# Gather throttling in the Pool block: overlapping the waits between half-tiles of indirect loads

A Trainium2 kernel in raw Bass, reviewed for correctness before it was run.

## The reference

~~~python
import numpy as np
import jax
import jax.numpy as jnp
def _softmax(x, axis=-1):
    return jax.nn.softmax(x, axis=axis)
def _gelu(x):
    return jax.nn.gelu(x, approximate=True)
def _silu(x):
    return jax.nn.silu(x)
def _sigmoid(x):
    return jax.nn.sigmoid(x)
def _layernorm(x, axis=-1, eps=1e-05):
    m = jnp.mean(x, axis=axis, keepdims=True)
    v = jnp.var(x, axis=axis, keepdims=True)
    return (x - m) / jnp.sqrt(v + eps)
def _scatter_add(tgt, idx, src, axis=0):
    return tgt.at[idx].add(src)
def _segment_sum(src, seg, n):
    return jax.ops.segment_sum(src, seg, n)
kernel_name = 'mk_dlrm_tower_d1_rec_r8_b513ad'
def setup_inputs(seed: int=0):
    np.random.seed(seed)
    _w = jnp.asarray
    def _rec_inputs():
        import jax
        import jax.numpy as jnp
        _tk = jax.random.key(seed)
        dense_ctx = jax.random.normal(jax.random.fold_in(_tk, 190), (2048, 16), jnp.float32)
        ids = jnp.stack([jax.random.randint(jax.random.fold_in(_tk, 200 + f), (2048,), 0, v, jnp.int32) for f, v in enumerate([125000, 125000, 125000, 1000, 1000, 1250, 1250, 12500, 1250, 12500, 1250, 1250, 1250, 1250, 1000, 1000, 12500, 12500, 12500, 1000, 1250, 1250, 12500, 1250, 1250, 1000, 12500, 1250, 1250, 1000, 1000, 1000, 1000, 1000, 1250, 1250, 1000, 1000, 1250, 1000])], axis=1)
        tbl_0 = 0.05 * jax.random.normal(jax.random.fold_in(_tk, 500 + 0), (125000, 64), jnp.float32)
        tbl_1 = 0.05 * jax.random.normal(jax.random.fold_in(_tk, 500 + 1), (125000, 64), jnp.float32)
        tbl_2 = 0.05 * jax.random.normal(jax.random.fold_in(_tk, 500 + 2), (125000, 64), jnp.float32)
        tbl_3 = 0.05 * jax.random.normal(jax.random.fold_in(_tk, 500 + 3), (1000, 64), jnp.float32)
        tbl_4 = 0.05 * jax.random.normal(jax.random.fold_in(_tk, 500 + 4), (1000, 64), jnp.float32)
        tbl_5 = 0.05 * jax.random.normal(jax.random.fold_in(_tk, 500 + 5), (1250, 64), jnp.float32)
        tbl_6 = 0.05 * jax.random.normal(jax.random.fold_in(_tk, 500 + 6), (1250, 64), jnp.float32)
        tbl_7 = 0.05 * jax.random.normal(jax.random.fold_in(_tk, 500 + 7), (12500, 64), jnp.float32)
        tbl_8 = 0.05 * jax.random.normal(jax.random.fold_in(_tk, 500 + 8), (1250, 64), jnp.float32)
        tbl_9 = 0.05 * jax.random.normal(jax.random.fold_in(_tk, 500 + 9), (12500, 64), jnp.float32)
        tbl_10 = 0.05 * jax.random.normal(jax.random.fold_in(_tk, 500 + 10), (1250, 64), jnp.float32)
        tbl_11 = 0.05 * jax.random.normal(jax.random.fold_in(_tk, 500 + 11), (1250, 64), jnp.float32)
        tbl_12 = 0.05 * jax.random.normal(jax.random.fold_in(_tk, 500 + 12), (1250, 64), jnp.float32)
        tbl_13 = 0.05 * jax.random.normal(jax.random.fold_in(_tk, 500 + 13), (1250, 64), jnp.float32)
        tbl_14 = 0.05 * jax.random.normal(jax.random.fold_in(_tk, 500 + 14), (1000, 64), jnp.float32)
        tbl_15 = 0.05 * jax.random.normal(jax.random.fold_in(_tk, 500 + 15), (1000, 64), jnp.float32)
        tbl_16 = 0.05 * jax.random.normal(jax.random.fold_in(_tk, 500 + 16), (12500, 64), jnp.float32)
        tbl_17 = 0.05 * jax.random.normal(jax.random.fold_in(_tk, 500 + 17), (12500, 64), jnp.float32)
        tbl_18 = 0.05 * jax.random.normal(jax.random.fold_in(_tk, 500 + 18), (12500, 64), jnp.float32)
        tbl_19 = 0.05 * jax.random.normal(jax.random.fold_in(_tk, 500 + 19), (1000, 64), jnp.float32)
        tbl_20 = 0.05 * jax.random.normal(jax.random.fold_in(_tk, 500 + 20), (1250, 64), jnp.float32)
        tbl_21 = 0.05 * jax.random.normal(jax.random.fold_in(_tk, 500 + 21), (1250, 64), jnp.float32)
        tbl_22 = 0.05 * jax.random.normal(jax.random.fold_in(_tk, 500 + 22), (12500, 64), jnp.float32)
        tbl_23 = 0.05 * jax.random.normal(jax.random.fold_in(_tk, 500 + 23), (1250, 64), jnp.float32)
        tbl_24 = 0.05 * jax.random.normal(jax.random.fold_in(_tk, 500 + 24), (1250, 64), jnp.float32)
        tbl_25 = 0.05 * jax.random.normal(jax.random.fold_in(_tk, 500 + 25), (1000, 64), jnp.float32)
        tbl_26 = 0.05 * jax.random.normal(jax.random.fold_in(_tk, 500 + 26), (12500, 64), jnp.float32)
        tbl_27 = 0.05 * jax.random.normal(jax.random.fold_in(_tk, 500 + 27), (1250, 64), jnp.float32)
        tbl_28 = 0.05 * jax.random.normal(jax.random.fold_in(_tk, 500 + 28), (1250, 64), jnp.float32)
        tbl_29 = 0.05 * jax.random.normal(jax.random.fold_in(_tk, 500 + 29), (1000, 64), jnp.float32)
        tbl_30 = 0.05 * jax.random.normal(jax.random.fold_in(_tk, 500 + 30), (1000, 64), jnp.float32)
        tbl_31 = 0.05 * jax.random.normal(jax.random.fold_in(_tk, 500 + 31), (1000, 64), jnp.float32)
        tbl_32 = 0.05 * jax.random.normal(jax.random.fold_in(_tk, 500 + 32), (1000, 64), jnp.float32)
        tbl_33 = 0.05 * jax.random.normal(jax.random.fold_in(_tk, 500 + 33), (1000, 64), jnp.float32)
        tbl_34 = 0.05 * jax.random.normal(jax.random.fold_in(_tk, 500 + 34), (1250, 64), jnp.float32)
        tbl_35 = 0.05 * jax.random.normal(jax.random.fold_in(_tk, 500 + 35), (1250, 64), jnp.float32)
        tbl_36 = 0.05 * jax.random.normal(jax.random.fold_in(_tk, 500 + 36), (1000, 64), jnp.float32)
        tbl_37 = 0.05 * jax.random.normal(jax.random.fold_in(_tk, 500 + 37), (1000, 64), jnp.float32)
        tbl_38 = 0.05 * jax.random.normal(jax.random.fold_in(_tk, 500 + 38), (1250, 64), jnp.float32)
        tbl_39 = 0.05 * jax.random.normal(jax.random.fold_in(_tk, 500 + 39), (1000, 64), jnp.float32)
        _rk = jax.random.fold_in(_tk, 7)
        W_top1 = 0.0354441 * jax.random.normal(jax.random.fold_in(_tk, 801), (796, 512), jnp.float32)
        W_top2 = 0.0441942 * jax.random.normal(jax.random.fold_in(_tk, 802), (512, 256), jnp.float32)
        W_top3 = 0.0625 * jax.random.normal(jax.random.fold_in(_tk, 803), (256, 1), jnp.float32)
        b_top1 = jnp.zeros((512,), jnp.float32)
        b_top2 = jnp.zeros((256,), jnp.float32)
        return (dense_ctx, ids, tbl_0, tbl_1, tbl_2, tbl_3, tbl_4, tbl_5, tbl_6, tbl_7, tbl_8, tbl_9, tbl_10, tbl_11, tbl_12, tbl_13, tbl_14, tbl_15, tbl_16, tbl_17, tbl_18, tbl_19, tbl_20, tbl_21, tbl_22, tbl_23, tbl_24, tbl_25, tbl_26, tbl_27, tbl_28, tbl_29, tbl_30, tbl_31, tbl_32, tbl_33, tbl_34, tbl_35, tbl_36, tbl_37, tbl_38, tbl_39, W_top1, b_top1, W_top2, b_top2, W_top3)
    dense_ctx, ids, tbl_0, tbl_1, tbl_2, tbl_3, tbl_4, tbl_5, tbl_6, tbl_7, tbl_8, tbl_9, tbl_10, tbl_11, tbl_12, tbl_13, tbl_14, tbl_15, tbl_16, tbl_17, tbl_18, tbl_19, tbl_20, tbl_21, tbl_22, tbl_23, tbl_24, tbl_25, tbl_26, tbl_27, tbl_28, tbl_29, tbl_30, tbl_31, tbl_32, tbl_33, tbl_34, tbl_35, tbl_36, tbl_37, tbl_38, tbl_39, W_top1, b_top1, W_top2, b_top2, W_top3 = _rec_inputs()
    def _L0_rec_setup():
        import jax, jax.numpy as jnp
        import numpy as np
        B, N, E = (1024, 40, 64)
        P = N * (N - 1) // 2
        def _pair_indices(n):
            row, col = ([], [])
            for i in range(n - 1):
                for j in range(i + 1, n):
                    row.append(i)
                    col.append(j)
            return (np.asarray(row), np.asarray(col))
        key = jax.random.key(seed)
        k1, k2 = jax.random.split(key)
        inputs = jax.random.normal(k1, (B, N, E), dtype=jnp.float32)
        std = float(np.sqrt(2.0 / (E + E)))
        param = jax.random.normal(k2, (E, P, E), dtype=jnp.float32) * std
        return {'inputs': inputs, 'param': param}
    _L0_rec_all = _L0_rec_setup()
    _L0_rec_in = {k: v for k, v in _L0_rec_all.items() if k in ('param',)}
    del _L0_rec_all
    return {'dense_ctx': dense_ctx, 'ids': ids, 'tbl_0': tbl_0, 'tbl_1': tbl_1, 'tbl_2': tbl_2, 'tbl_3': tbl_3, 'tbl_4': tbl_4, 'tbl_5': tbl_5, 'tbl_6': tbl_6, 'tbl_7': tbl_7, 'tbl_8': tbl_8, 'tbl_9': tbl_9, 'tbl_10': tbl_10, 'tbl_11': tbl_11, 'tbl_12': tbl_12, 'tbl_13': tbl_13, 'tbl_14': tbl_14, 'tbl_15': tbl_15, 'tbl_16': tbl_16, 'tbl_17': tbl_17, 'tbl_18': tbl_18, 'tbl_19': tbl_19, 'tbl_20': tbl_20, 'tbl_21': tbl_21, 'tbl_22': tbl_22, 'tbl_23': tbl_23, 'tbl_24': tbl_24, 'tbl_25': tbl_25, 'tbl_26': tbl_26, 'tbl_27': tbl_27, 'tbl_28': tbl_28, 'tbl_29': tbl_29, 'tbl_30': tbl_30, 'tbl_31': tbl_31, 'tbl_32': tbl_32, 'tbl_33': tbl_33, 'tbl_34': tbl_34, 'tbl_35': tbl_35, 'tbl_36': tbl_36, 'tbl_37': tbl_37, 'tbl_38': tbl_38, 'tbl_39': tbl_39, 'W_top1': W_top1, 'b_top1': b_top1, 'W_top2': W_top2, 'b_top2': b_top2, 'W_top3': W_top3, 'L0_rec_param': _L0_rec_in['param']}
def reference(dense_ctx, ids, tbl_0, tbl_1, tbl_2, tbl_3, tbl_4, tbl_5, tbl_6, tbl_7, tbl_8, tbl_9, tbl_10, tbl_11, tbl_12, tbl_13, tbl_14, tbl_15, tbl_16, tbl_17, tbl_18, tbl_19, tbl_20, tbl_21, tbl_22, tbl_23, tbl_24, tbl_25, tbl_26, tbl_27, tbl_28, tbl_29, tbl_30, tbl_31, tbl_32, tbl_33, tbl_34, tbl_35, tbl_36, tbl_37, tbl_38, tbl_39, W_top1, b_top1, W_top2, b_top2, W_top3, L0_rec_param):
    import jax
    import jax.numpy as jnp
    def _L0_rec_ref(inputs, param):
        import jax, jax.numpy as jnp
        import numpy as np
        B, N, E = (1024, 40, 64)
        P = N * (N - 1) // 2
        def _pair_indices(n):
            row, col = ([], [])
            for i in range(n - 1):
                for j in range(i + 1, n):
                    row.append(i)
                    col.append(j)
            return (np.asarray(row), np.asarray(col))
        n = inputs.shape[1]
        rowidx, colidx = _pair_indices(n)
        p = inputs[:, rowidx]
        q = inputs[:, colidx]
        out = jnp.einsum('bie,fie,bif->bi', p, param, q)
        return out[:, None, :]
    e = jnp.stack([tbl_0[ids[:, 0]], tbl_1[ids[:, 1]], tbl_2[ids[:, 2]], tbl_3[ids[:, 3]], tbl_4[ids[:, 4]], tbl_5[ids[:, 5]], tbl_6[ids[:, 6]], tbl_7[ids[:, 7]], tbl_8[ids[:, 8]], tbl_9[ids[:, 9]], tbl_10[ids[:, 10]], tbl_11[ids[:, 11]], tbl_12[ids[:, 12]], tbl_13[ids[:, 13]], tbl_14[ids[:, 14]], tbl_15[ids[:, 15]], tbl_16[ids[:, 16]], tbl_17[ids[:, 17]], tbl_18[ids[:, 18]], tbl_19[ids[:, 19]], tbl_20[ids[:, 20]], tbl_21[ids[:, 21]], tbl_22[ids[:, 22]], tbl_23[ids[:, 23]], tbl_24[ids[:, 24]], tbl_25[ids[:, 25]], tbl_26[ids[:, 26]], tbl_27[ids[:, 27]], tbl_28[ids[:, 28]], tbl_29[ids[:, 29]], tbl_30[ids[:, 30]], tbl_31[ids[:, 31]], tbl_32[ids[:, 32]], tbl_33[ids[:, 33]], tbl_34[ids[:, 34]], tbl_35[ids[:, 35]], tbl_36[ids[:, 36]], tbl_37[ids[:, 37]], tbl_38[ids[:, 38]], tbl_39[ids[:, 39]]], axis=1)
    z = _L0_rec_ref(e, L0_rec_param)
    z = z.reshape(z.shape[0], -1)
    h = jnp.concatenate([z, dense_ctx], axis=1)
    h = jnp.maximum(h @ W_top1 + b_top1, 0.0)
    h = jnp.maximum(h @ W_top2 + b_top2, 0.0)
    y = h @ W_top3
    return y
_drawn_inputs = setup_inputs
def setup_inputs(seed=0):
    import zlib
    import numpy as np
    out = dict(_drawn_inputs(seed))
    spreads = {'b_top1': (0.0, 0.1), 'b_top2': (0.0, 0.1)}
    factors = {}
    for name, (base, spread) in spreads.items():
        noise = np.random.default_rng([zlib.crc32(name.encode()), seed]).standard_normal(out[name].shape)
        drawn = base * np.exp(spread * noise) if base else spread * noise
        out[name] = jnp.asarray(drawn.astype(out[name].dtype))
    for name, factor in factors.items():
        out[name] = (out[name] * factor).astype(out[name].dtype)
    return out
~~~

## The kernel before

This version passed the check below.

~~~python
from contextlib import ExitStack
import concourse.bass as bass
from concourse import mybir
F32 = mybir.dt.float32
I32 = mybir.dt.int32
ALU = mybir.AluOpType
ACT = mybir.ActivationFunctionType
P = 128
E = 64
FIELDS = 40
BATCH = 2048
DENSE = 16
H1, H2 = 512, 256
TILES = FIELDS // 2
NB = 512
CHUNKS = BATCH // NB
BT = NB // P
UNITS = [(m, k) for m in range(TILES) for k in range(m + 1)]
NU = len(UNITS)
BLOCKS = [(u, jj, k == m) for u, (m, k) in enumerate(UNITS) for jj in ((0, 1) if k < m else (1,))]
NBLK = len(BLOCKS)
BLOCKS_OF = [[b for b, (v, _, _) in enumerate(BLOCKS) if v == u] for u in range(NU)]
ALL_UNITS = CHUNKS * NU
ALL_TILES = CHUNKS * TILES
LAST_ROW = NU - TILES
IDX = FIELDS * BT
PIECE = 15
NPIECE = NU // PIECE
PW = PIECE * P
W_SLOTS = 3
G_SLOTS = 8
RING = 7
PROD_SLOTS = 12
LAG = 3
SUMS = 16
COLS = 4
GROUPS = NBLK // SUMS
Z_FIRST = [0, 4, 8, 12, 16, 20, 23, 25]
ZT = len(Z_FIRST) - 1
Z_SLOTS = ZT + 2
DENSE_TILE = 5
DENSE_AT = (24, 56)
DENSE_PART = 8
HEAD_TILES = 4
TOWER_ROW = 7
KH1, KH2 = H1 // P, H2 // P
STEPS = KH1 + KH2 + 1
def pair(i, j):
    return i * FIELDS - i * (i + 1) // 2 + j - i - 1
def first_unit(m):
    return m * (m + 1) // 2
def z_tile_of(g):
    return max(t for t in range(ZT) if Z_FIRST[t] <= g)
def z_row(b):
    t = z_tile_of(b // SUMS)
    v = b - Z_FIRST[t] * SUMS
    return t, 32 * (v % COLS) + 2 * (v // COLS)
def prep_at(tile):
    c, m = divmod(tile, TILES)
    if c == 0 and m < HEAD_TILES + 1:
        return first_unit(m)
    if c == 0 and m < 10:
        return first_unit(m) - 2
    if m < HEAD_TILES:
        return (c - 1) * NU + LAST_ROW + 6 + 3 * m
    return c * NU + first_unit(m - 1) + 1
def group_at(group):
    c, g = divmod(group, GROUPS)
    return c * NU + BLOCKS[SUMS * g + SUMS - 1][0] + LAG
def groups_before(unit):
    c, u = divmod(unit, NU)
    return c * GROUPS + BLOCKS_OF[u][-1] // SUMS + 1
def step_at(c, s):
    return (c + 1) * NU + first_unit(TOWER_ROW + s) + 4
TILES_AT = {}
for _t in range(ALL_TILES):
    TILES_AT.setdefault(prep_at(_t), []).append(_t)
STEPS_AT = {step_at(_c, _s): (_c, _s) for _c in range(CHUNKS - 1) for _s in range(STEPS)}
def bank_plan():
    takers = []
    for unit in range(ALL_UNITS):
        takers += [("tile", t) for t in TILES_AT.get(unit, ())]
        if unit in STEPS_AT:
            c, s = STEPS_AT[unit]
            takers.append(("step", c * STEPS + s))
        takers += [("unit", unit)] * len(BLOCKS_OF[unit % NU])
    takers += [("step", (CHUNKS - 1) * STEPS + s) for s in range(STEPS)]
    banks, before, owner = {}, {}, [None] * RING
    for i, taker in enumerate(takers):
        banks.setdefault(taker, []).append(i % RING)
        before.setdefault(taker, []).append(owner[i % RING])
        owner[i % RING] = taker
    return banks, before
BANKS, BEFORE = bank_plan()
def bilinear_tower(nc, tables, idx, dense_t, weights, w1z, b1c, w2p, b2c, w3c, out):
    with ExitStack() as ctx:
        def sb(name, shape, dt=F32):
            return ctx.enter_context(nc.sbuf_tensor(name, shape, dt))
        def ps(name, shape):
            return ctx.enter_context(nc.psum_tensor(name, shape, F32))
        def sem(name):
            return ctx.enter_context(nc.semaphore(name))
        idx_all = sb("idx_all", [P, CHUNKS * IDX], I32)
        rows = sb("rows", [P, G_SLOTS, BT, 2 * E])
        e_t = sb("e_t", [P, TILES, NB])
        w = sb("w", [P, W_SLOTS, PW])
        prod = sb("prod", [P, PROD_SLOTS, 2, NB])
        z_t = sb("z_t", [P, Z_SLOTS, NB])
        w1 = sb("w1", [P, ZT * H1])
        w2 = sb("w2", [P, KH1, H2])
        w3 = sb("w3", [P, KH2])
        b1 = sb("b1", [P, KH1])
        b2 = sb("b2", [P, KH2])
        h1 = sb("h1", [P, KH1, NB])
        h2 = sb("h2", [P, KH2, NB])
        ident = sb("ident", [P, P])
        strip = sb("strip", [P, 62])
        y = h1[0:1, 0, :]
        ring = ps("ring", [P, RING, NB])
        z_ps = ps("z_ps", [P, NB])
        consts = sem("consts")
        strip_written = sem("strip_written")
        idx_in = sem("idx_in")
        mlp_in = sem("mlp_in")
        gathered = [sem(f"gathered{i}") for i in range(G_SLOTS)]
        w_in = [sem(f"w_in{i}") for i in range(W_SLOTS)]
        dense_in = sem("dense_in")
        transposed = sem("transposed")
        e_ready = sem("e_ready")
        t_ready = sem("t_ready")
        t_free = sem("t_free")
        summed = sem("summed")
        z_copied = sem("z_copied")
        step_ps = sem("step_ps")
        step_done = sem("step_done")
        y_out = sem("y_out")
        block = ctx.enter_context(nc.Block())
        @block.sync
        def _(sp):
            def load(piece):
                slot, n = piece % W_SLOTS, piece % NPIECE
                sp.dma_start(w[:, slot, :], weights[:, n * PW:(n + 1) * PW]).then_inc(w_in[slot], 16)
            sp.dma_start(idx_all[:, :IDX], idx[:, :IDX]).then_inc(idx_in, 16)
            load(0)
            sp.wait_ge(transposed, 1)
            sp.dma_start(idx_all[:, IDX:], idx[:, IDX:]).then_inc(idx_in, 16)
            for piece in range(1, W_SLOTS):
                load(piece)
            for dst, src in ((b1[:, :], b1c), (b2[:, :], b2c), (w3[:, :], w3c), (w2[:, :, :], w2p), (w1[:, :], w1z)):
                sp.dma_start(dst, src).then_inc(mlp_in, 16)
            for piece in range(W_SLOTS, CHUNKS * NPIECE):
                sp.wait_ge(t_ready, (piece - W_SLOTS + 1) * PIECE)
                load(piece)
        @block.gpsimd
        def _(pool):
            nc.gpsimd.memset(ident[:, :], 0.0).then_inc(consts, 1)
            pool.wait_ge(consts, 1)
            nc.gpsimd.affine_select(out=ident[:, :], in_=ident[:, :], compare_op=ALU.not_equal, fill=1.0,
                                    base=0, pattern=[[-1, P]], channel_multiplier=1).then_inc(consts, 1)
            pool.wait_ge(idx_in, 16)
            for tile in range(ALL_TILES):
                c, m = divmod(tile, TILES)
                slot = tile % G_SLOTS
                if tile == TILES:
                    pool.wait_ge(idx_in, 32)
                if tile >= G_SLOTS:
                    pool.wait_ge(transposed, tile - G_SLOTS + 1)
                for f in range(2):
                    for t in range(BT):
                        col = c * IDX + (m * 2 + f) * BT + t
                        nc.gpsimd.indirect_dma_start(
                            out=rows[:, slot, t, E * f:E * f + E], out_offset=None, in_=tables[m * 2 + f],
                            in_offset=bass.IndirectOffsetOnAxis(ap=idx_all[:, col:col + 1], axis=0),
                        ).then_inc(gathered[slot], 16)
                    if tile > 0 or f > 0:
                        pool.wait_ge(gathered[slot], 16 * (BT * (f + 1) + 2 * BT * (tile // G_SLOTS)))
        @block.scalar
        def _(act):
            def prepare(tile):
                c, m = divmod(tile, TILES)
                act.wait_ge(transposed, tile + 1)
                if c > 0:
                    act.wait_ge(t_free, (c - 1) * NU + LAST_ROW + m + 1)
                nc.scalar.activation(e_t[:, m, :], ring[:, BANKS["tile", tile][0], :], ACT.Copy).then_inc(e_ready, 1)
            def copy_z(c, t):
                slot = (c * ZT + t) % Z_SLOTS
                act.wait_ge(summed, c * GROUPS + Z_FIRST[t + 1])
                nc.scalar.activation(z_t[:, slot, :], z_ps[:, :], ACT.Copy).then_inc(z_copied, 1)
                if t == DENSE_TILE:
                    act.wait_ge(z_copied, c * ZT + t + 1)
                    for part, row in enumerate(DENSE_AT):
                        act.dma_start(z_t[row:row + DENSE_PART, slot, :],
                                      dense_t[DENSE_PART * part:DENSE_PART * part + DENSE_PART,
                                              c * NB:c * NB + NB]).then_inc(dense_in, 16)
            def finish_step(c, s):
                src = ring[:, BANKS["step", c * STEPS + s][0], :]
                act.wait_ge(step_ps, c * STEPS + s + 1)
                if s < KH1:
                    if s == 0 and c > 0:
                        act.wait_ge(y_out, 16 * c)
                    nc.scalar.activation(h1[:, s, :], src, ACT.Relu, bias=b1[:, s:s + 1]).then_inc(step_done, 1)
                elif s < KH1 + KH2:
                    h = s - KH1
                    nc.scalar.activation(h2[:, h, :], src, ACT.Relu, bias=b2[:, h:h + 1]).then_inc(step_done, 1)
                else:
                    nc.scalar.activation(y, src[0:1, :], ACT.Copy).then_inc(step_done, 1)
                    act.wait_ge(step_done, (c + 1) * STEPS)
                    act.dma_start(out[:, c * NB:c * NB + NB], y).then_inc(y_out, 16)
            mlp_waited = False
            for unit in range(ALL_UNITS + LAG + 1):
                c, u = divmod(unit, NU)
                for tile in TILES_AT.get(unit, ()):
                    prepare(tile)
                if 0 < c < CHUNKS:
                    if not mlp_waited:
                        act.wait_ge(mlp_in, 5 * 16)
                        mlp_waited = True
                    if unit in STEPS_AT:
                        finish_step(*STEPS_AT[unit])
                for done in (c - 1, c):
                    for t in range(ZT):
                        if 0 <= done < CHUNKS and group_at(done * GROUPS + Z_FIRST[t + 1] - 1) == unit:
                            if (done, t) != (CHUNKS - 1, ZT - 1):
                                copy_z(done, t)
            c = CHUNKS - 1
            copy_z(c, ZT - 1)
            for s in range(STEPS):
                finish_step(c, s)
            act.wait_ge(y_out, 16 * CHUNKS)
        @block.vector
        def _(dve):
            nc.vector.memset(strip[:, :], 0.0).then_inc(strip_written, 1)
            dve.wait_ge(strip_written, 1)
            nc.vector.memset(strip[0:E, 30:31], 1.0).then_inc(strip_written, 1)
            nc.vector.memset(strip[E:P, 31:32], 1.0).then_inc(strip_written, 1)
            for unit in range(ALL_UNITS):
                c, u = divmod(unit, NU)
                m, k = UNITS[u]
                dve.wait_ge(t_ready, unit + 1)
                if unit >= PROD_SLOTS:
                    dve.wait_ge(summed, groups_before(unit - PROD_SLOTS))
                dst, banks = prod[:, unit % PROD_SLOTS, :, :], BANKS["unit", unit]
                if k == m:
                    nc.vector.tensor_tensor(dst[:, 1, :], ring[:, banks[0], :], e_t[:, k, :],
                                            ALU.mult).then_inc(t_free, 1)
                elif banks[1] == banks[0] + 1:
                    nc.vector.tensor_tensor(dst, ring[:, banks[0]:banks[0] + 2, :],
                                            e_t[:, k, :].unsqueeze(1).broadcast_to([P, 2, NB]),
                                            ALU.mult).then_inc(t_free, 1)
                else:
                    nc.vector.tensor_tensor(dst[:, 0, :], ring[:, banks[0], :], e_t[:, k, :], ALU.mult)
                    nc.vector.tensor_tensor(dst[:, 1, :], ring[:, banks[1], :], e_t[:, k, :],
                                            ALU.mult).then_inc(t_free, 1)
        @block.tensor
        def _(pe):
            pe.wait_ge(consts, 2)
            pe.wait_ge(strip_written, 3)
            def take_bank(taker, i=0):
                before = BEFORE[taker][i]
                if before is not None and before not in BEFORE[taker][:i]:
                    kind, n = before
                    pe.wait_ge({"unit": t_free, "tile": e_ready, "step": step_done}[kind], n + 1)
                return ring[:, BANKS[taker][i], :]
            def transpose_tile(tile):
                slot = tile % G_SLOTS
                pe.wait_ge(gathered[slot], (tile // G_SLOTS + 1) * 2 * BT * 16)
                dst = take_bank(("tile", tile))
                for t in range(BT):
                    last = nc.tensor.transpose(dst[:, P * t:P * t + P], rows[:, slot, t, :], ident[:, :])
                last.then_inc(transposed, 1)
            def bilinear(unit):
                c, u = divmod(unit, NU)
                m, k = UNITS[u]
                piece = unit // PIECE
                slot, o = piece % W_SLOTS, unit % PIECE * P
                if k == 0:
                    pe.wait_ge(e_ready, c * TILES + m + 1)
                if unit % PIECE == 0:
                    pe.wait_ge(w_in[slot], 16 * (piece // W_SLOTS + 1))
                for i, jj in enumerate((0, 1) if k < m else (1,)):
                    field = slice(E * jj, E * jj + E)
                    last = nc.tensor.matmul(take_bank(("unit", unit), i), w[field, slot, o:o + P], e_t[field, m, :],
                                            start=True, stop=True)
                last.then_inc(t_ready, 1)
            def sum_group(group):
                c, g = divmod(group, GROUPS)
                t = z_tile_of(g)
                if g == Z_FIRST[t] and c * ZT + t > 0:
                    pe.wait_ge(z_copied, c * ZT + t)
                pe.wait_ge(t_free, group_at(group) - LAG + 1)
                for b in range(SUMS * g, SUMS * g + SUMS):
                    u, jj, _ = BLOCKS[b]
                    v = b - Z_FIRST[t] * SUMS
                    col, r = v % COLS, v // COLS
                    last = nc.tensor.matmul(z_ps[32 * col:32 * col + 32, :], strip[:, 30 - 2 * r:62 - 2 * r],
                                            prod[:, (c * NU + u) % PROD_SLOTS, jj, :], start=r == 0,
                                            stop=b + COLS >= Z_FIRST[t + 1] * SUMS)
                last.then_inc(summed, 1)
            def layer1(c, h, t, dst):
                return nc.tensor.matmul(dst, w1[:, t * H1 + P * h:t * H1 + P * h + P],
                                        z_t[:, (c * ZT + t) % Z_SLOTS, :], start=t == 0, stop=t == ZT - 1)
            def layer2(h, k, dst):
                return nc.tensor.matmul(dst, w2[:, k, P * h:P * h + P], h1[:, k, :], start=k == 0, stop=k == KH1 - 1)
            def layer3(k, dst):
                return nc.tensor.matmul(dst, w3[:, k:k + 1], h2[:, k, :], start=k == 0, stop=k == KH2 - 1)
            def tower_step(c, s):
                dst = take_bank(("step", c * STEPS + s))
                if s < KH1:
                    if s == 0:
                        pe.wait_ge(mlp_in, 5 * 16)
                        pe.wait_ge(z_copied, (c + 1) * ZT)
                        pe.wait_ge(dense_in, (c + 1) * 32)
                    for t in range(ZT):
                        last = layer1(c, s, t, dst)
                elif s < KH1 + KH2:
                    pe.wait_ge(step_done, c * STEPS + KH1)
                    for k in range(KH1):
                        last = layer2(s - KH1, k, dst)
                else:
                    pe.wait_ge(step_done, c * STEPS + KH1 + KH2)
                    for k in range(KH2):
                        last = layer3(k, dst[0:1, :])
                last.then_inc(step_ps, 1)
            group = 0
            for unit in range(ALL_UNITS):
                c = unit // NU
                for tile in TILES_AT.get(unit, ()):
                    transpose_tile(tile)
                if unit in STEPS_AT:
                    tower_step(*STEPS_AT[unit])
                bilinear(unit)
                while group < CHUNKS * GROUPS and group_at(group) <= unit:
                    sum_group(group)
                    group += 1
            c = CHUNKS - 1
            first = take_bank(("step", c * STEPS))
            pe.wait_ge(z_copied, c * ZT + ZT - 1)
            pe.wait_ge(dense_in, (c + 1) * 32)
            for t in range(ZT - 1):
                layer1(c, 0, t, first)
            while group < CHUNKS * GROUPS:
                sum_group(group)
                group += 1
            banks = [first] + [take_bank(("step", c * STEPS + s)) for s in range(1, KH1)]
            for s in range(1, KH1):
                for t in range(ZT - 1):
                    layer1(c, s, t, banks[s])
            pe.wait_ge(z_copied, (c + 1) * ZT)
            for s in range(KH1):
                layer1(c, s, ZT - 1, banks[s]).then_inc(step_ps, 1)
            banks = [take_bank(("step", c * STEPS + s)) for s in range(KH1, STEPS)]
            for k in range(KH1):
                pe.wait_ge(step_done, c * STEPS + k + 1)
                for h in range(KH2):
                    last = layer2(h, k, banks[h])
                    if k == KH1 - 1:
                        last.then_inc(step_ps, 1)
            for k in range(KH2):
                pe.wait_ge(step_done, c * STEPS + KH1 + k + 1)
                last = layer3(k, banks[KH2][0:1, :])
            last.then_inc(step_ps, 1)
def kernel(**inputs):
    import numpy as np
    import concourse.bacc as bacc
    from concourse.bass_utils import run_bass_kernel_spmd
    tables = [np.ascontiguousarray(inputs[f"tbl_{f}"]) for f in range(FIELDS)]
    ids = np.asarray(inputs["ids"]).reshape(CHUNKS, BT, P, FIELDS)
    idx = np.ascontiguousarray(ids.transpose(2, 0, 3, 1).reshape(P, CHUNKS * IDX))
    order = []
    for u, jj, half in BLOCKS:
        m, k = UNITS[u]
        j = 2 * m + jj
        order += [pair(2 * k, j), pair(2 * k, j) if half else pair(2 * k + 1, j)]
    param = np.asarray(inputs["L0_rec_param"])
    weights = np.zeros((P, NU, 2, E), param.dtype)
    for b, (u, jj, half) in enumerate(BLOCKS):
        weights[E * jj:E * jj + E, u, 0] = param[:, order[2 * b]]
        if not half:
            weights[E * jj:E * jj + E, u, 1] = param[:, order[2 * b + 1]]
    weights = weights.reshape(P, NU * P)
    w_top1 = np.asarray(inputs["W_top1"])
    w1z = np.zeros((ZT, P, H1), w_top1.dtype)
    for b, (u, jj, half) in enumerate(BLOCKS):
        t, r = z_row(b)
        w1z[t, r] = w_top1[order[2 * b]]
        if not half:
            w1z[t, r + 1] = w_top1[order[2 * b + 1]]
    w_dense = w_top1[FIELDS * (FIELDS - 1) // 2:]
    for part, row in enumerate(DENSE_AT):
        w1z[DENSE_TILE, row:row + DENSE_PART] = w_dense[DENSE_PART * part:DENSE_PART * part + DENSE_PART]
    arrays = {
        "idx": idx,
        "dense_t": np.ascontiguousarray(np.asarray(inputs["dense_ctx"]).T),
        "weights": weights,
        "w1z": np.ascontiguousarray(w1z.transpose(1, 0, 2).reshape(P, ZT * H1)),
        "b1c": np.ascontiguousarray(np.asarray(inputs["b_top1"]).reshape(H1 // P, P).T),
        "w2p": np.ascontiguousarray(np.asarray(inputs["W_top2"]).reshape(H1 // P, P, H2).transpose(1, 0, 2)),
        "b2c": np.ascontiguousarray(np.asarray(inputs["b_top2"]).reshape(H2 // P, P).T),
        "w3c": np.ascontiguousarray(np.asarray(inputs["W_top3"]).reshape(H2 // P, P).T),
    }
    nc = bacc.Bacc("TRN2", target_bir_lowering=False, num_devices=1)
    def dram(name, a):
        return nc.dram_tensor(name, a.shape, mybir.dt.from_np(a.dtype), kind="ExternalInput").ap()
    table_aps = [dram(f"tbl_{f}", a) for f, a in enumerate(tables)]
    aps = {name: dram(name, a) for name, a in arrays.items()}
    out = nc.dram_tensor("y_out_dram", (1, BATCH), F32, kind="ExternalOutput").ap()
    bilinear_tower(nc, table_aps, aps["idx"], aps["dense_t"], aps["weights"], aps["w1z"], aps["b1c"], aps["w2p"],
                   aps["b2c"], aps["w3c"], out)
    arrays.update({f"tbl_{f}": a for f, a in enumerate(tables)})
    r = run_bass_kernel_spmd(nc, [arrays], core_ids=[0])
    return r.results[0]["y_out_dram"].reshape(BATCH, 1)
~~~

## The change

The Pool engine gathers embedding rows in half-tiles of four indirect DMAs. Before the change it waited for each half to land before issuing the next, except after tile 0's first half. The new code issues a half and then waits only for the half before it, so that descriptor generation and transfer overlap while at most eight gathers stay in flight. TensorE still waits for a tile's full count before it transposes that tile.

~~~diff
--- before.py
+++ after.py
@@ -172,9 +172,11 @@
                             out=rows[:, slot, t, E * f:E * f + E], out_offset=None, in_=tables[m * 2 + f],
                             in_offset=bass.IndirectOffsetOnAxis(ap=idx_all[:, col:col + 1], axis=0),
                         ).then_inc(gathered[slot], 16)
                     if tile > 0 or f > 0:
-                        pool.wait_ge(gathered[slot], 16 * (BT * (f + 1) + 2 * BT * (tile // G_SLOTS)))
+                        done = tile if f > 0 else tile - 1
+                        pool.wait_ge(gathered[done % G_SLOTS],
+                                     16 * (BT * (2 - f) + 2 * BT * (done // G_SLOTS)))
         @block.scalar
         def _(act):
             def prepare(tile):
                 c, m = divmod(tile, TILES)
~~~

## The check

The check is the build for the chip, then a run in the instruction-level simulator with its race detector on. The run must end, and the outputs must be finite and agree with the reference within bounds. The ways it can end:

A. it passes
B. a data race: two accesses to the same memory (SBUF, PSUM or DRAM) that nothing orders, a PSUM bank conflict among them
C. a semaphore race: a wait that different increments can meet, or an increment or clear that is not ordered with a wait and can change what the wait sees
D. deadlock or hang: instructions wait on each other for ever, whether the build finds the cycle, the simulator stops, or the run times out
E. NaN or inf turns up in an output or on the way
F. wrong values: finite, but they differ from the reference by more than the check allows
G. a read of memory that was never written or still holds another tile's data, or an access out of bounds
H. the build refuses the kernel: no space, an operand or instruction that the hardware rules do not allow, or a check of the builder such as low-precision accumulation
I. the chip stops the program with an error

## The review, before the run

Only the wait after each group of `BT = 4` gathers on Pool has changed. The questions are which increments each wait can see, and whether anything else relied on the old wait.

**Counts.** Each tile makes 2·4 gathers of +16 on `gathered[tile % 8]`, which is 128 per visit. With q = tile // 8, the second-half wait (`f = 1`, `done = tile`) asks for 16·(4 + 8q) = 64 + 128q. The first-half wait (`f = 0`, `done = tile - 1`) asks the previous tile's semaphore for 128·(q' + 1), with q' = (tile − 1) // 8. Both values are reachable, and tile 0 with `f = 0` is still skipped.

**`f = 0` wait.** When it runs, all eight gathers of tile − 1 have been issued and nothing later uses that semaphore. It asks for the whole total, so only the full set can meet it. Safe.

**`f = 1` wait.** This is the least trusted place. For tile 0, gathers 0–3 are issued with no wait, then gathers 4–7, all on `gathered[0]`. Only then does Pool wait for 64, with up to 128 on the way.

For tile 1, gathers 0–3 go out and Pool waits on `gathered[0] >= 128`, which concerns another semaphore. Gathers 4–7 then go out, and Pool waits for `gathered[1] >= 64`. Again eight unordered gathers feed one semaphore while the wait asks for half their sum. The same holds for all 80 tiles, at 64 + 128q.

A DMA's +16 comes from up to 16 engines that finish independently. The Trainium skill's "DMA: Bandwidth & Descriptors" says that two DMAs in flight on one semaphore can let a wait pass early, because the later one's increments fill the count. Issue from the same queue does not order completions. So 64 can be reached with part of the second half and only part of the first.

**Contrast with the old code.** For tile > 0 the first half was drained before the second was issued. For tile 0, which skipped that wait, the next wait asked for all 128. Every old wait equalled everything issued so far. `idx_in` follows the same discipline: its second load is held behind `sp.wait_ge(transposed, 1)`, after Pool has passed `idx_in >= 16`.

**Does data depend on the loose wait?** No. TensorE waits `(tile // G_SLOTS + 1) * 2 * BT * 16`, the full total, before reading `rows`. The ambiguous wait only throttles Pool, so wrong values or a memory race are unlikely. A detector that checks semaphore use would object to the wait itself, whether or not data is guarded. The change passes only if the detector treats gathers on one queue as completing in order.

**Slot reuse.** A gather for tile t ≥ 8 waits `transposed >= t - 7`. TensorE raised that after its full `gathered` wait, so write-after-read and write-after-write on `rows` are ordered. The same chain puts the next visit's increments after TensorE's earlier wait.

**Index loads.** `idx_in >= 16` precedes the first gather, and `idx_in >= 32` is taken at tile 20. Unchanged.

**In-flight depth.** At most eight gathers, which the old code already reached at tile 0. No new ring or space pressure.

**Deadlock.** Each Pool wait depends on gathers already issued. The `transposed` wait looks eight tiles back. No cycle.

**End of kernel.** Pool no longer waits for the last tile's second half, but TensorE does, and the output depends on it.

**Untouched.** PSUM ring plan, shapes, dtypes, weights, numerics and initialisation.

The open suspicion is the wait for 64 + 128q with both halves outstanding, and no line of the code closes it.

Chances: A 20%, B 3%, C 72%, D 2%, E 0.5%, F 1%, G 0.5%, H 0.5%, I 0.5%.

Forecast: C.

## The result

The version failed with a semaphore race.

~~~text
SemaphoreRace: Pool (I-203) waits for semaphore $104 gathered0 >= 64, which can be met by Pool (I-179) (incremented it to 16), Pool (I-182) (incremented it to 32), Pool (I-185) (incremented it to 48), Pool (I-188) (incremented it to 64) and also by Pool (I-191) (incremented it to 80), Pool (I-194) (incremented it to 96), Pool (I-197) (incremented it to 112), Pool (I-200) (incremented it to 128): on hardware the wait may pass after either.
~~~

## The repair

A later version passed the same check. Against the failing version:

~~~diff
--- before.py
+++ after.py
@@ -122,7 +122,7 @@
         strip_written = sem("strip_written")
         idx_in = sem("idx_in")
         mlp_in = sem("mlp_in")
-        gathered = [sem(f"gathered{i}") for i in range(G_SLOTS)]
+        gathered = [[sem(f"gathered{i}_{f}") for f in range(2)] for i in range(G_SLOTS)]
         w_in = [sem(f"w_in{i}") for i in range(W_SLOTS)]
         dense_in = sem("dense_in")
         transposed = sem("transposed")
@@ -171,11 +171,10 @@
                         nc.gpsimd.indirect_dma_start(
                             out=rows[:, slot, t, E * f:E * f + E], out_offset=None, in_=tables[m * 2 + f],
                             in_offset=bass.IndirectOffsetOnAxis(ap=idx_all[:, col:col + 1], axis=0),
-                        ).then_inc(gathered[slot], 16)
+                        ).then_inc(gathered[slot][f], 16)
                     if tile > 0 or f > 0:
                         done = tile if f > 0 else tile - 1
-                        pool.wait_ge(gathered[done % G_SLOTS],
-                                     16 * (BT * (2 - f) + 2 * BT * (done // G_SLOTS)))
+                        pool.wait_ge(gathered[done % G_SLOTS][1 - f], 16 * BT * (done // G_SLOTS + 1))
         @block.scalar
         def _(act):
             def prepare(tile):
@@ -265,7 +264,8 @@
                 return ring[:, BANKS[taker][i], :]
             def transpose_tile(tile):
                 slot = tile % G_SLOTS
-                pe.wait_ge(gathered[slot], (tile // G_SLOTS + 1) * 2 * BT * 16)
+                for f in range(2):
+                    pe.wait_ge(gathered[slot][f], (tile // G_SLOTS + 1) * BT * 16)
                 dst = take_bank(("tile", tile))
                 for t in range(BT):
                     last = nc.tensor.transpose(dst[:, P * t:P * t + P], rows[:, slot, t, :], ident[:, :])
~~~

## Why

**The fault.** The change makes Pool wait for the first half of a tile alone after it has issued the second half, while both halves still increment the same semaphore:

`).then_inc(gathered[slot], 16)`

`done = tile if f > 0 else tile - 1`

`16 * (BT * (2 - f) + 2 * BT * (done // G_SLOTS))`

**The order of events for tile 0.**
1. With `f = 0`, Pool issues four gathers on `gathered[0]`. The condition `tile > 0 or f > 0` is false, so it does not wait.
2. With `f = 1`, Pool issues four more gathers on `gathered[0]`. Eight increments of 16 are now due, 128 in all.
3. Pool then waits on `gathered[0]` for 16·(4·(2 − 1) + 0) = 64, which is half of what is due.

This is the message exactly. The increments named run from 16 to 128, so they are the first eight on that semaphore, which are tile 0's. The first four, to 64, are the first half. The next four, to 128, are the second half. The wait is meant to say that the first half has landed. Issue order does not order completions, so increments of the second half can fill the count.

By arithmetic the same holds at every tile: the `f = 1` wait asks for 64 + 128·(tile // 8) while 128 + 128·(tile // 8) has been issued. The message shows only tile 0. The `f = 0` wait is sound: it asks for the previous tile's whole total, when all eight of its gathers have been issued.

The version before did not have this race because every Pool wait on a `gathered` semaphore asked for everything issued so far on it. For `tile > 0` the first half was awaited before the second was issued, and for tile 0 the only wait was for 128.

**The repair.** Three edits act together.
- `gathered = [[sem(f"gathered{i}_{f}") for f in range(2)] for i in range(G_SLOTS)]` and `).then_inc(gathered[slot][f], 16)` give each half its own semaphore. This removes the fault, since the second half can no longer add to the first half's count.
- `pool.wait_ge(gathered[done % G_SLOTS][1 - f], 16 * BT * (done // G_SLOTS + 1))` asks for 64 per visit. That is the full sum issued on that half's semaphore when the wait runs. At `f = 1` it waits for the first half of the same tile, and at `f = 0` for the second half of the tile before.
- In `transpose_tile`, the loop `for f in range(2):` with its wait follows from the split. No single semaphore now carries the old total, so TensorE waits for both. It keeps the guard on `rows` but does not itself cure the race.

The next visit to a slot cannot disturb these waits. Pool's own waits come earlier in its program. Its `transposed` wait also holds the new gathers until TensorE has passed its waits for that slot.

This is a cure and not only a silenced check: each wait is now met by exactly the gathers it is meant for, and the intended overlap of half-tiles is kept. The passing run covers the three edits together; no run of parts is shown. The line computing `done` is unchanged and was not wrong.

**Not settled.** The evidence does not show whether the failing version would have produced right values if the detector had let it run on, nor whether the overlap gains any time.

## On a chip

The Trainium skill's "DMA: Bandwidth & Descriptors" says a wait can pass early when two DMAs in flight share a semaphore, so on a chip Pool could run ahead with up to twelve gathers incomplete instead of eight. By the code the data stays guarded, because TensorE waits for the full total before it reads `rows` and slot reuse waits on `transposed`. Whether the extra depth would overfill Pool's descriptor space is not shown.

## The review in hindsight

The review was right. The deciding step was to compare the value asked for with the increments already due: "eight unordered gathers feed one semaphore while the wait asks for half their sum". It then kept two questions apart: whether data depends on the wait, which it does not, and whether the wait itself is ambiguous, which it is. It also explained why the earlier version passed: "Every old wait equalled everything issued so far".

One step contradicts its own finding. It says "In-flight depth. At most eight gathers". That bound holds only if the `f = 1` wait means what it says. If that wait passes on a mixture of both halves, all eight gathers of the tile may still be incomplete. The next tile's first four are then issued before the next wait on a `gathered` semaphore, which makes twelve. The bound should have been stated as depending on the doubtful wait. This did not affect the forecast.

## What to carry to other kernels

When a change moves a DMA wait behind further issues, compare the awaited value with the sum of all increments that can be issued on that semaphore before the wait passes. If the wait asks for less, later DMAs can help to meet it unless something holds them until the earlier ones have completed; a shared queue does not. Give each group that is in flight beside another and must be awaited separately its own semaphore and wait for its full sum. Check that the next use of that semaphore is held until its waiters have passed or the earlier increments have completed, and update every other waiter on the old one. A wait used only to throttle is subject to the same check as one that guards data.
